# A decoder of attention, quantised feed-forward, Fourier attention and expert stages

A Trainium2 kernel in raw Bass, and a series of changes to it. Each change is traced through the code, then its result is given.

The kernel keeps 32 tiles of 128 rows in `k.x` and runs its stages over them, each with one step function per engine. `over_tiles` calls a step for t from 0, through a two-step loop with alternating parity, to a tail of `skew` extra steps, and `live(t, s)` lets a block work on tile t-s. In quantised_ffn, tensor fills the PSUM views HB, HT, XT and Y, scalar takes `ROUND` off again and applies the gelu, vector scales, rounds by adding `ROUND`, adds the residual and normalises, and gpsimd adds the bias `k.b2` and computes the reciprocal deviation. Buffers such as `k.wide`, `k.r` and `fs` have two slots chosen by tile parity, while `ht`, `k.xtq` and the PSUM views have one. In this stage counting semaphores order the engines: each scalar, vector or gpsimd instruction, and the last matmul or transpose of a block, adds 1 to its semaphore, and a consumer or a rewriter waits for the count of the tile concerned.

## The inputs

The reference program's inputs, by name, type and shape:

~~~text
x: float32 [64, 64, 256]
ctx_2048: float32 [64, 64, 256]
mask_BxSx4224_bf0: bool [64, 64, 528]
mask_BxSxS2_ff0: float32 [64, 64, 64]
L0_attn_Wq: float32 [256, 256]
L0_attn_bq: float32 [256]
L0_attn_Wk: float32 [256, 256]
L0_attn_bk: float32 [256]
L0_attn_Wv: float32 [256, 256]
L0_attn_bv: float32 [256]
L0_attn_Wo: float32 [256, 256]
L0_attn_bo: float32 [256]
L0_attn_slopes: float32 [16]
L0_xattn_wq: float32 [256, 256]
L0_xattn_wk: float32 [256, 256]
L0_xattn_wv: float32 [256, 256]
L0_xattn_wo: float32 [256, 256]
L0_ffn_W1: float32 [1024, 256]
L0_ffn_B1: float32 [1024]
L0_ffn_W2: float32 [256, 1024]
L0_ffn_B2: float32 [256]
L1_attn_W_q: float32 [256, 256]
L1_attn_W_kv: float32 [256, 256]
L1_attn_W_o: float32 [256, 256]
L1_xattn_wq: float32 [256, 256]
L1_xattn_bq: float32 [256]
L1_xattn_wk: float32 [256, 256]
L1_xattn_bk: float32 [256]
L1_xattn_wv: float32 [256, 256]
L1_xattn_bv: float32 [256]
L1_xattn_wo: float32 [256, 256]
L1_xattn_bo: float32 [256]
L1_ffn_Wr: float32 [256, 8]
L1_ffn_Wg: float32 [8, 256, 176]
L1_ffn_Wu: float32 [8, 256, 176]
L1_ffn_Wd: float32 [8, 176, 256]
L1_ffn_Sg: float32 [256, 704]
L1_ffn_Su: float32 [256, 704]
L1_ffn_Sd: float32 [704, 256]
L1_ffn_Wsg: float32 [256, 1]
~~~

## The kernel

This version passes the check below. Parts that the changes do not touch are left out, as marked.

~~~python
from contextlib import ExitStack
import numpy as np
import concourse.bass as bass
from concourse import mybir
from concourse.alu_op_type import AluOpType as ALU
F32 = mybir.dt.float32
BF16 = mybir.dt.bfloat16
ACT = mybir.ActivationFunctionType
X = mybir.AxisListType.X
XY = mybir.AxisListType.XY
ABSMAX = bass.bass_isa.ReduceOp.absmax
BATCH, SEQ, D = 64, 64, 256
P = 128
NT = BATCH * SEQ // P
KC = D // P
H, HD = 16, 16
HQ = 4
F1 = 1024
E8, FE, FS = 8, 176, 704
NU = E8 + FS // FE
FH = NU * FE
NH = -(-FH // P)
QMAX = 127.0
QEPS = 1e-8
EPS = 1e-5
ROUND = 1.5 * 2.0 ** 23
N_READY = 16
class Named:
    pass
def past(count):
    return not isinstance(count, int) or count > 0
# ... lines 32 to 36 left out
def over_tiles(eng, skew, step):
    lead = 6 if skew > 3 else 4
    for t in range(lead):
        step(t, t % 2)
    with eng.Fori(lead, NT - 1, 2) as i:
        step(i, 0)
        step(i + 1, 1)
    for t in range(NT, NT + skew):
        step(t, t % 2)
def landed(u, parity, n):
    return 8 * n * (u - parity) + 16 * n
def live(t, s):
    return not isinstance(t, int) or 0 <= t - s < NT
# ... lines 50 to 53 left out
def declare(nc, ctx, io):
    def sb(name, shape, dt=F32):
        return ctx.enter_context(nc.sbuf_tensor(name, shape, dt))
    k = Named()
    k.nc, k.io, k.sb = nc, io, sb
    k.sem = lambda name: ctx.enter_context(nc.semaphore(name))
    k.ps = ctx.enter_context(nc.psum_tensor("ps", [P, 8, 512], F32))
# ... lines 61 to 73 left out
    k.sc = sb("scores", [P, 2, H, SEQ])
    k.wide = k.sc[:].rearrange("p b h j -> p b (h j)")
    k.mx, k.ri = sb("row_max", [P, 2, H]), sb("row_inv", [P, H])
    k.pt = sb("probs_t", [P, 8, P])
# ... lines 78 to 86 left out
    k.rstd = sb("rstd", [P, 2, 1])
    k.ln_sum, k.ln_stats, k.ln_mv, k.ln_eps, k.ln_rstd, k.x_ready = (
        k.sem("ln_" + n) for n in ("sum", "stats", "mv", "eps", "rstd", "x_ready"))
    return k
def norm_stats(k, dve, ph, u, p):
    dve.wait_ge(k.ln_sum, ph * NT + u + 1)
    dve.bn_stats(k.bn[:, p, :], k.r[:, p, :]).then_inc(k.ln_stats, 1)
    apart(k, dve, ph * NT + u + 1)
    dve.wait_ge(k.ln_stats, ph * NT + u + 1)
    dve.bn_aggr(k.mv[:, p, :], k.bn[:, p, :]).then_inc(k.ln_mv, 1)
def norm_rstd(k, pool, ph, u, p):
    apart(k, pool, ph * NT + u + 1)
    pool.wait_ge(k.ln_mv, ph * NT + u + 1)
    pool.tensor_scalar(k.rstd[:, p, :], k.mv[:, p, 1:2], EPS, None, ALU.add).then_inc(k.ln_eps, 1)
    pool.wait_ge(k.ln_eps, ph * NT + u + 1)
    pool.tensor_tensor(k.rstd[:, p, :], k.rstd[:, p, :], k.half[:, 0:1], ALU.pow).then_inc(k.ln_rstd, 1)
def norm_apply(k, dve, ph, u, p, out):
    dve.wait_ge(k.ln_rstd, ph * NT + u + 1)
    dve.tensor_scalar(out, k.r[:, p, :], k.mv[:, p, 0:1], k.rstd[:, p, :], ALU.subtract,
                      ALU.mult).then_inc(k.x_ready, 1)
def setup(k):
# ... lines 108 to 121 left out
    k.c0 = {n: w("c0_" + n, [P, KC, D]) for n in ("wq", "wk", "wv", "wo")}
    k.w1q = sb("w1q", [P, KC, F1], BF16)
    k.w2q = sb("w2q", [P, F1 // P, D], BF16)
    k.b1, k.b2 = w("b1", [P, F1]), w("b2", [P, D])
    w1f = k.shared[:, 0:2048].rearrange("p (c n) -> p c n", c=KC)
    w2f = k.shared[:, 2048:4096].rearrange("p (c n) -> p c n", c=F1 // P)
    k.gmax, k.wscale = sb("gmax", [P, 2]), sb("wscale", [P, 2])
    amax, wrq = sb("amax", [P, 6]), sb("wrq", [P, 6])
# ... lines 130 to 156 left out
    NX = 8
# ... lines 158 to 175 left out
    def vector(e):
# ... lines 177 to 205 left out
        done(e.tensor_scalar(k.w1q[:], w1f, ROUND, None, ALU.subtract))
        done(e.tensor_scalar(k.w2q[:], w2f, ROUND, None, ALU.subtract))
        for j in range(2):
            e.wait_ge(s_tr, j + 1)
# ... lines 210 to 247 left out
    def scalar(e):
        e.wait_ge(s_ld, n_loads)
        e.wait_ge(k.w_done, N_READY)
    return {"sync": load, "gpsimd": pool, "vector": vector, "tensor": tensor, "scalar": scalar}
def heads_attention(k, ph, cross):
# ... lines 253 to 255 left out
    if not cross:
        k.heads = Named()
        (k.heads.kproj, k.heads.vproj, k.heads.q_out, k.heads.k_out, k.heads.v_out, k.heads.scored,
            k.heads.biased, k.heads.maxed, k.heads.shifted, k.heads.exped, k.heads.inverted,
            k.heads.turned, k.heads.p_a, k.heads.weighed, k.heads.o_norm, k.heads.o_turned,
            k.heads.ot_out, k.heads.y_done, k.heads.bias_in) = (
            k.sem("h_" + n) for n in ("kproj", "vproj", "q_out", "k_out", "v_out", "scored", "biased", "maxed",
            "shifted", "exped", "inverted", "turned", "p_a", "weighed", "o_norm", "o_turned",
            "ot_out", "y_done", "bias_in"))
    s = k.heads
    base = NT if cross else 0
# ... lines 267 to 271 left out
    S, PT, QK, V, O, Y = ps[:, 0:2, :], ps[:, 2:4, :], ps[:, 4, :], ps[:, 5, :], ps[:, 6, 0:272], ps[:, 7, :]
    O = O.rearrange("p (g n) -> p g n", g=8)
    OT, YY = Y[:, 0:D], Y[:, D:2 * D]
# ... lines 275 to 278 left out
        def step(t, p):
            if live(t, 0):
                if past(t - 1):
                    e.wait_ge(s.vproj, base + t - 1)
                if cross:
                    if past(t - 1):
                        e.wait_ge(s.scored, base + t - 1)
                    if past(t - 1):
                        e.wait_ge(s.biased, base + t - 1)
                e.dma_start(k.xt[:, p], io["ctx_t" if cross else "x_t"][t]).then_inc(loaded[p], 16)
                if cross:
                    e.wait_ge(k.q_ready, NT)
                    e.dma_start(k.qt[:, p], k.q_all[:, t]).then_inc(loaded[p], 16)
                    e.dma_start(k.msk[:, p], io["mask"][t]).then_inc(loaded[p], 16)
        over_tiles(e, 4, step)
    def tensor(e):
        def step(t, p):
# ... lines 296 to 311 left out
            if live(t, 3):
# ... lines 313 to 316 left out
                if past(b + t - 3):
                    e.wait_ge(k.ln_sum, b + t - 3)
                for c in range(KC):
                    m = e.transpose(OT[:, c * P:(c + 1) * P], k.on[:, c * P:(c + 1) * P], k.ident[:])
# ... lines 321 to 328 left out
            if live(t, 3):
                e.wait_ge(s.ot_out, base + t - 2)
                for c in range(KC):
                    m = e.matmul(YY, (k.xtq if cross else k.ot)[:, c, :], (k.c1_woq if cross else k.a0["wo"])[:, c, :],
                                 start=(c == 0), stop=(c == KC - 1))
                m.then_inc(s.y_done, 1)
            if live(t, 0):
                e.wait_ge(loaded[p], landed(t, p, n_in))
# ... lines 337 to 368 left out
    def scalar(e):
        def step(t, p):
            q = 1 - p
            if live(t, 3):
                e.wait_ge(s.o_turned, base + t - 2)
                if past(t - 3):
                    e.wait_ge(s.y_done, base + t - 3)
                if cross:
                    nc.scalar.activation(k.xtq[:], OT.rearrange("p (c n) -> p c n", c=KC), ACT.Copy,
# ... lines 378 to 409 left out
    def vector(e):
        def step(t, p):
# ... lines 412 to 424 left out
            if live(t, 4):
                norm_apply(k, e, ph, t - 4, p, k.x[:, t - 4, :])
            if live(t, 0):
                e.wait_ge(s.kproj, base + t + 1)
# ... lines 429 to 439 left out
            if live(t, 3):
                e.wait_ge(s.y_done, base + t - 2)
                e.wait_ge(s.bias_in, base + t - 2)
                if cross:
                    e.scalar_tensor_tensor(out=k.r[:, q, :], in0=YY, scalar=k.om[:, q, 1:2], in1=k.c1_so[:],
                                           op0=ALU.mult, op1=ALU.mult).then_inc(cs.y_scaled, 1)
                else:
                    e.tensor_tensor(k.r[:, q, :], YY, k.x[:, t - 3, :], ALU.add).then_inc(k.ln_sum, 1)
            if live(t, 2):
                e.wait_ge(s.inverted, base + t - 1)
# ... lines 450 to 454 left out
            if live(t, 3) and cross:
                e.wait_ge(cs.y_scaled, t - 2)
                e.tensor_tensor(k.r[:, q, :], k.r[:, q, :], k.x[:, t - 3, :], ALU.add).then_inc(k.ln_sum, 1)
            if live(t, 2) and cross:
                e.wait_ge(s.o_norm, base + t - 1)
# ... lines 460 to 467 left out
            if live(t, 3):
                norm_stats(k, e, ph, t - 3, q)
            if live(t, 2) and cross:
                e.wait_ge(cs.o_inv, t - 1)
                e.tensor_scalar(k.on[:], k.on[:], k.om[:, p, 2:3], ROUND, ALU.mult, ALU.add).then_inc(cs.o_out, 1)
        over_tiles(e, 4, step)
    def gpsimd(e):
        def step(t, p):
            q = 1 - p
            if live(t, 1):
                e.wait_ge(s.maxed, base + t)
                e.tensor_tensor(k.sc[:, q], k.sc[:, q], k.mx[:, q].unsqueeze(2).broadcast_to([P, H, SEQ]),
                                ALU.subtract).then_inc(s.shifted, 1)
            if live(t, 3):
                norm_rstd(k, e, ph, t - 3, q)
            if live(t, 0):
                if cross:
                    e.wait_ge(k.q_ready, NT)
                e.tensor_tensor(k.x[:, t, :], k.x[:, t, :], (k.c1_bo if cross else k.a0_bo)[:],
                                ALU.add).then_inc(s.bias_in, 1)
        over_tiles(e, 4, step)
    return {"sync": sync, "gpsimd": gpsimd, "vector": vector, "tensor": tensor, "scalar": scalar}
def quantised_queries(k, ph):
# ... lines 491 to 497 left out
    XT, Q, QT = ps[:, 0, 0:D], ps[:, 1, 0:D], ps[:, 2, 0:D]
    def vector(e):
        if past(b):
            e.wait_ge(k.x_ready, b)
        def step(t, p):
            q = 1 - p
            if live(t, 0):
                if past(t - 1):
                    e.wait_ge(s.rounded, t - 1)
                e.tensor_reduce(k.om[:, p, 0:1], k.x[:, t, :], X, ALU.max, apply_absolute_value=True).then_inc(s.maxed, 1)
                e.wait_ge(s.maxed, t + 1)
                if past(t - 1):
                    e.wait_ge(s.dequant, t - 1)
                e.tensor_scalar(k.om[:, p, 1:2], k.om[:, p, 0:1], 1.0 / QMAX, QEPS, ALU.mult,
                                ALU.max).then_inc(s.scaled, 1)
                e.wait_ge(s.scaled, t + 1)
                e.reciprocal(k.om[:, p, 2:3], k.om[:, p, 1:2]).then_inc(s.inverted, 1)
                e.wait_ge(s.inverted, t + 1)
                if past(t - 1):
                    e.wait_ge(s.turned, t - 1)
                e.tensor_scalar(k.xs[:, p, :], k.x[:, t, :], k.om[:, p, 2:3], ROUND, ALU.mult,
                                ALU.add).then_inc(s.rounded, 1)
            if live(t, 1):
                e.wait_ge(s.projected, t)
                if past(t - 2):
                    e.wait_ge(s.q_turned, t - 2)
                e.scalar_tensor_tensor(out=k.r[:, q, :], in0=Q, scalar=k.om[:, q, 1:2], in1=k.c1_sq[:],
                                       op0=ALU.mult, op1=ALU.mult).then_inc(s.dequant, 1)
                e.wait_ge(s.dequant, t)
                e.tensor_tensor(k.r[:, q, :], k.r[:, q, :], k.c1_bq[:], ALU.add).then_inc(s.q_rows, 1)
        over_tiles(e, 2, step)
    def tensor(e):
        def step(t, p):
            if live(t, 1):
                e.wait_ge(s.xt_out, t)
                if past(t - 1):
                    e.wait_ge(s.dequant, t - 1)
                for c in range(KC):
                    m = e.matmul(Q, k.xtq[:, c, :], k.c1_wqq[:, c, :], start=(c == 0), stop=(c == KC - 1))
                m.then_inc(s.projected, 1)
            if live(t, 0):
                e.wait_ge(s.rounded, t + 1)
                if past(t):
                    e.wait_ge(s.xt_out, t)
                for c in range(KC):
                    m = e.transpose(XT[:, c * P:(c + 1) * P], k.xs[:, p, c * P:(c + 1) * P], k.ident[:])
                m.then_inc(s.turned, 1)
            if live(t, 2):
                e.wait_ge(s.q_rows, t - 1)
                if past(t - 2):
                    e.wait_ge(k.q_ready, t - 2)
                for c in range(KC):
                    m = e.transpose(QT[:, c * P:(c + 1) * P], k.r[:, p, c * P:(c + 1) * P], k.ident[:])
                m.then_inc(s.q_turned, 1)
        over_tiles(e, 2, step)
        e.wait_ge(k.q_ready, NT)
    def scalar(e):
        def step(t, p):
            if live(t, 0):
                e.wait_ge(s.turned, t + 1)
                if past(t):
                    e.wait_ge(s.projected, t)
                nc.scalar.activation(k.xtq[:], XT.rearrange("p (c n) -> p c n", c=KC), ACT.Copy,
                                     bias=-ROUND).then_inc(s.xt_out, 1)
            if live(t, 2):
                e.wait_ge(s.q_turned, t - 1)
                nc.scalar.copy(k.q_all[:, t - 2], QT.rearrange("p (c n) -> p c n", c=KC)).then_inc(k.q_ready, 1)
        over_tiles(e, 2, step)
    return {"vector": vector, "tensor": tensor, "scalar": scalar}
def wide_attention(k, ph):
# ... lines 568 to 570 left out
    (s.x_turned, s.xt_out, s.qk, s.v, s.q_out, s.k_out, s.v_out, s.scored, s.maxed, s.negated,
        s.exped, s.inverted, s.turned, s.pt_out, s.weighed, s.o_out, s.y_done) = (
        k.sem("wa_" + n) for n in ("x_turned", "xt_out", "qk", "v", "q_out", "k_out", "v_out",
        "scored", "maxed", "negated", "exped", "inverted", "turned", "pt_out", "weighed", "o_out", "y_done"))
    s.staged = [k.sem("wa_staged_even"), k.sem("wa_staged_odd")]
    s.ctx = [k.sem("wa_ctx_even"), k.sem("wa_ctx_odd")]
# ... lines 577 to 581 left out
    XT, V, S, PT, O, Y = (ps[:, 0, 0:D], ps[:, 2, :], ps[:, 3, 0:P], ps[:, 4, 0:P], ps[:, 5, 0:D],
                          ps[:, 6, 0:D])
    QK = (ps[:, 1, 0:D], ps[:, 7, 0:D])
    W, SCALE = k.c0, D ** -0.5
# ... lines 586 to 588 left out
        def step(t, p):
            q = 1 - p
            if live(t, 0):
                stage_rows(k, e, t, p, s.staged, s.x_turned)
            if live(t, 1):
                if past(t - 2):
                    e.wait_ge(s.scored, t - 2)
                for c in range(KC):
                    e.dma_start(kk[:, q, c, :, 0, :], io["ctx_t"][t - 1, :, c, :, 0, :]).then_inc(s.ctx[q], 16)
                if past(t - 2):
                    e.wait_ge(s.weighed, t - 2)
                e.dma_start(vv[0:SEQ, q], io["ctx"][t - 1]).then_inc(s.ctx_v[q], 16)
        over_tiles(e, 4, step)
    def gpsimd(e):
        def step(t, p):
            if live(t, 3):
                norm_rstd(k, e, ph, t - 3, 1 - p)
        over_tiles(e, 4, step)
    def tensor(e):
        def step(t, p):
# ... lines 609 to 663 left out
            if live(t, 3):
                e.wait_ge(s.o_out, t - 2)
                if past(b + t - 3):
                    e.wait_ge(k.ln_sum, b + t - 3)
                for c in range(KC):
                    m = e.matmul(Y, k.ot[:, c, :], W["wo"][:, c, :], start=(c == 0), stop=(c == KC - 1))
                m.then_inc(s.y_done, 1)
        over_tiles(e, 4, step)
        e.wait_ge(k.x_ready, b + NT)
# ... lines 673 to 690 left out
                nc.scalar.copy(k.qt[:, 0], QK[0].rearrange("p (c n) -> p c n", c=KC)).then_inc(s.q_out, 1)
                e.wait_ge(s.v, t)
                if past(t - 2):
                    e.wait_ge(s.weighed, t - 2)
                nc.scalar.copy(vv[SEQ:P, q], V[SEQ:P, :].rearrange("p (b n) -> p b n", b=2)).then_inc(s.v_out, 1)
            if live(t, 0):
                e.wait_ge(s.x_turned, t + 1)
                if past(t):
                    e.wait_ge(s.v, t)
                nc.scalar.copy(k.xt1[:], XT.rearrange("p (c n) -> p c n", c=KC)).then_inc(s.xt_out, 1)
        over_tiles(e, 4, step)
    def vector(e):
        def step(t, p):
            q = 1 - p
            if live(t, 2):
                e.wait_ge(s.scored, t - 1)
                e.tensor_reduce(st[:, p, 0:1], S, X, ALU.max).then_inc(s.maxed, 1)
                e.wait_ge(s.maxed, t - 1)
                e.tensor_scalar(st[:, p, 1:2], st[:, p, 0:1], -SCALE, None, ALU.mult).then_inc(s.negated, 1)
            if live(t, 4):
                norm_apply(k, e, ph, t - 4, p, k.x[:, t - 4, :])
            if live(t, 3):
                e.wait_ge(s.exped, t - 2)
                e.reciprocal(st[:, q, 3:4], st[:, q, 2:3]).then_inc(s.inverted, 1)
            if live(t, 1):
                e.wait_ge(s.qk, t)
                if past(t - 2):
                    e.wait_ge(s.scored, t - 2)
                for c in range(KC):
                    m = e.tensor_copy(kk[:, q, c, :, 1, :], QK[1][:, c * P:(c + 1) * P].rearrange(
                        "p (b j) -> p b j", b=2))
                m.then_inc(s.k_out, 1)
            if live(t, 3):
                e.wait_ge(s.weighed, t - 2)
                if past(t - 3):
                    e.wait_ge(s.y_done, t - 3)
                e.tensor_copy(k.ot[:], O.rearrange("p (c n) -> p c n", c=KC)).then_inc(s.o_out, 1)
                e.wait_ge(s.y_done, t - 2)
                e.wait_ge(s.inverted, t - 2)
                e.scalar_tensor_tensor(out=k.r[:, q, :], in0=Y, scalar=st[:, q, 3:4], in1=k.x[:, t - 3, :],
                                       op0=ALU.mult, op1=ALU.add).then_inc(k.ln_sum, 1)
                norm_stats(k, e, ph, t - 3, q)
        over_tiles(e, 4, step)
    return {"sync": sync, "gpsimd": gpsimd, "vector": vector, "tensor": tensor, "scalar": scalar}
def quantised_ffn(k, ph):
    nc, ps = k.nc, k.ps
    b = ph * NT
    s = Named()
    (s.bias_in, s.maxed, s.inverted, s.scaled, s.out_scale, s.rounded, s.x_turned, s.xt_out, s.hidden, s.pre,
        s.gelu, s.h_max, s.h_inv, s.h_scale, s.h_out_scale, s.h_rounded, s.h_turned, s.ht_a, s.y_done) = (
        k.sem("ff_" + n) for n in ("bias_in", "maxed", "inverted", "scaled", "out_scale", "rounded", "x_turned",
        "xt_out", "hidden", "pre", "gelu", "h_max", "h_inv", "h_scale", "h_out_scale", "h_rounded", "h_turned",
        "ht_a", "y_done"))
    ht = k.shared[:, 3968:4480].bitcast(BF16).rearrange("p (c n) -> p c n", c=F1 // P)
    fs = k.sb("ffn_scales", [P, 2, 8])
    XT, HB, HT, Y = ps[:, 0, 0:D], ps[:, 1:3, :], ps[:, 3:5, :], ps[:, 5, 0:D]
    def gpsimd(e):
        def step(t, p):
            if live(t, 2):
                norm_rstd(k, e, ph, t - 2, p)
            if live(t, 0):
                e.wait_ge(s.rounded, t + 1)
                e.tensor_tensor(k.x[:, t, :], k.x[:, t, :], k.b2[:], ALU.add).then_inc(s.bias_in, 1)
        over_tiles(e, 2, step)
    def vector(e):
        if past(b):
            e.wait_ge(k.x_ready, b)
        def step(t, p):
            q = 1 - p
            if live(t, 1):
                e.wait_ge(s.hidden, t)
                e.wait_ge(s.out_scale, t)
                if past(t - 2):
                    e.wait_ge(s.h_turned, t - 2)
                e.scalar_tensor_tensor(out=k.wide[:, q], in0=HB.rearrange("p b n -> p (b n)"),
                                       scalar=fs[:, q, 2:3], in1=k.b1[:], op0=ALU.mult,
                                       op1=ALU.add).then_inc(s.pre, 1)
            if live(t, 0):
                e.tensor_reduce(fs[:, p, 0:1], k.x[:, t, :], X, ALU.max, apply_absolute_value=True).then_inc(s.maxed, 1)
            if live(t, 3):
                norm_apply(k, e, ph, t - 3, q, k.x[:, t - 3, :])
            if live(t, 0):
                e.wait_ge(s.maxed, t + 1)
                e.reciprocal(fs[:, p, 1:2], fs[:, p, 0:1]).then_inc(s.inverted, 1)
                e.tensor_scalar(fs[:, p, 2:3], fs[:, p, 0:1], k.wscale[:, 0:1], None, ALU.mult).then_inc(s.out_scale, 1)
                e.wait_ge(s.inverted, t + 1)
                e.tensor_scalar(fs[:, p, 3:4], fs[:, p, 1:2], QMAX, None, ALU.mult).then_inc(s.scaled, 1)
                e.wait_ge(s.scaled, t + 1)
                if past(t - 1):
                    e.wait_ge(s.x_turned, t - 1)
                e.tensor_scalar(k.xs[:, p, :], k.x[:, t, :], fs[:, p, 3:4], ROUND, ALU.mult,
                                ALU.add).then_inc(s.rounded, 1)
            if live(t, 1):
                e.wait_ge(s.gelu, t)
                e.tensor_reduce(fs[:, q, 4:5], k.wide[:, q], X, ALU.max, apply_absolute_value=True).then_inc(s.h_max, 1)
            if live(t, 2):
                e.wait_ge(s.y_done, t - 1)
                e.wait_ge(s.bias_in, t - 1)
                e.wait_ge(s.h_out_scale, t - 1)
                e.scalar_tensor_tensor(out=k.r[:, p, :], in0=Y, scalar=fs[:, p, 6:7], in1=k.x[:, t - 2, :],
                                       op0=ALU.mult, op1=ALU.add).then_inc(k.ln_sum, 1)
            if live(t, 1):
                e.wait_ge(s.h_max, t)
                e.reciprocal(fs[:, q, 5:6], fs[:, q, 4:5]).then_inc(s.h_inv, 1)
                e.tensor_scalar(fs[:, q, 6:7], fs[:, q, 4:5], k.wscale[:, 1:2], None, ALU.mult).then_inc(s.h_out_scale, 1)
                e.wait_ge(s.h_inv, t)
                e.tensor_scalar(fs[:, q, 7:8], fs[:, q, 5:6], QMAX, None, ALU.mult).then_inc(s.h_scale, 1)
            if live(t, 2):
                norm_stats(k, e, ph, t - 2, p)
            if live(t, 1):
                e.wait_ge(s.h_scale, t)
                e.tensor_scalar(k.wide[:, q], k.wide[:, q], fs[:, q, 7:8], ROUND, ALU.mult,
                                ALU.add).then_inc(s.h_rounded, 1)
        over_tiles(e, 3, step)
    def tensor(e):
        def step(t, p):
            q = 1 - p
            if live(t, 1):
                e.wait_ge(s.xt_out, t)
                if past(t - 1):
                    e.wait_ge(s.pre, t - 1)
                for n in range(2):
                    for c in range(KC):
                        m = e.matmul(HB[:, n, :], k.xtq[:, c, :], k.w1q[:, c, n * 512:(n + 1) * 512],
                                     start=(c == 0), stop=(c == KC - 1))
                m.then_inc(s.hidden, 1)
            if live(t, 2):
                e.wait_ge(s.h_rounded, t - 1)
                if past(t - 2):
                    e.wait_ge(s.ht_a, t - 2)
                for n in range(F1 // P):
                    m = e.transpose(HT[:, n // 4, n % 4 * P:(n % 4 + 1) * P], k.wide[:, p, n * P:(n + 1) * P],
                                    k.ident[:])
                m.then_inc(s.h_turned, 1)
            if live(t, 0):
                e.wait_ge(s.rounded, t + 1)
                if past(t):
                    e.wait_ge(s.xt_out, t)
                for c in range(KC):
                    m = e.transpose(XT[:, c * P:(c + 1) * P], k.xs[:, p, c * P:(c + 1) * P], k.ident[:])
                m.then_inc(s.x_turned, 1)
            if live(t, 2):
                e.wait_ge(s.ht_a, t - 1)
                if past(b + t - 2):
                    e.wait_ge(k.ln_sum, b + t - 2)
                for n in range(F1 // P):
                    m = e.matmul(Y, ht[:, n, :], k.w2q[:, n, :], start=(n == 0), stop=(n == F1 // P - 1))
                m.then_inc(s.y_done, 1)
        over_tiles(e, 2, step)
        e.wait_ge(k.x_ready, b + NT)
    def scalar(e):
        def step(t, p):
            q = 1 - p
            if live(t, 2):
                e.wait_ge(s.h_turned, t - 1)
                if past(t - 2):
                    e.wait_ge(s.y_done, t - 2)
                nc.scalar.activation(ht, HT.rearrange("p b (n i) -> p (b n) i", n=4), ACT.Copy,
                                     bias=-ROUND).then_inc(s.ht_a, 1)
            if live(t, 1):
                e.wait_ge(s.pre, t)
                nc.scalar.activation(k.wide[:, q], k.wide[:, q], ACT.Gelu_apprx_tanh).then_inc(s.gelu, 1)
            if live(t, 0):
                e.wait_ge(s.x_turned, t + 1)
                if past(t):
                    e.wait_ge(s.hidden, t)
                nc.scalar.activation(k.xtq[:], XT.rearrange("p (c n) -> p c n", c=KC), ACT.Copy,
                                     bias=-ROUND).then_inc(s.xt_out, 1)
        over_tiles(e, 2, step)
    return {"gpsimd": gpsimd, "vector": vector, "tensor": tensor, "scalar": scalar}
def fourier_attention(k, ph):
    nc, ps = k.nc, k.ps
    b = ph * NT
    s = Named()
    (s.x_turned, s.xt_out, s.projected, s.squared, s.norm2, s.root, s.inv, s.normed, s.q_turned, s.qt_out,
        s.cumulated, s.p_main, s.p_cross, s.p_sum, s.y_done) = (
        k.sem("fa_" + n) for n in ("x_turned", "xt_out", "projected", "squared", "norm2", "root", "inv",
        "normed", "q_turned", "qt_out", "cumulated", "p_main", "p_cross", "p_sum", "y_done"))
    n2 = k.sb("norms", [P, 2, 2 * H])
    qk = k.shared[:, 2304:3328].rearrange("p (q n) -> p q n", q=2)
    pr = k.shared[:, 3328:4096].rearrange("p (q c n) -> p q c n", q=2, c=3)
    cr = k.shared[:, 4096:4352].rearrange("p (c n) -> p c n", c=2)
    sq = k.wide[:, 0, 0:2 * D]
    s.staged = [k.sem("fa_staged_even"), k.sem("fa_staged_odd")]
    XT, QT, C, Y = ps[:, 0, 0:D], ps[:, 2, 0:D], ps[:, 3, 0:D], ps[:, 4, 0:D]
    A = (ps[:, 1, :], ps[:, 5, :])
    def sync(e):
        if past(b):
            e.wait_ge(k.x_ready, b)
        def step(t, p):
            if live(t, 0):
                stage_rows(k, e, t, p, s.staged, s.x_turned)
        over_tiles(e, 4, step)
    def gpsimd(e):
        def step(t, p):
            q = 1 - p
            if live(t, 2):
                e.wait_ge(s.p_cross, 2 * (t - 1))
                if past(t - 3):
                    e.wait_ge(s.y_done, t - 3)
                e.tensor_tensor(pr[:, p, 2, :], cr[:, 0, :], cr[:, 1, :], ALU.add).then_inc(s.p_sum, 1)
            if live(t, 3):
                norm_rstd(k, e, ph, t - 3, q)
        over_tiles(e, 4, step)
    def tensor(e):
        def step(t, p):
            q = 1 - p
            if live(t, 1):
                e.wait_ge(s.xt_out, t)
                if past(t - 2):
                    e.wait_ge(s.normed, t - 2)
                for i in range(KC):
                    m = e.matmul(A[q], k.xt1[:, i, :], k.f_in[:, i, :], start=(i == 0), stop=(i == KC - 1))
                m.then_inc(s.projected, 1)
            if live(t, 0):
                e.wait_ge(s.staged[p], landed(t, p, 1))
                if past(t):
                    e.wait_ge(s.xt_out, t)
                for c in range(KC):
                    m = e.transpose(XT[:, c * P:(c + 1) * P], k.xs[:, p, c * P:(c + 1) * P], k.ident[:])
                m.then_inc(s.x_turned, 1)
            if live(t, 2):
                e.wait_ge(s.normed, t - 1)
                if past(t - 2):
                    e.wait_ge(s.qt_out, t - 2)
                if past(2 * (t - 2)):
                    e.wait_ge(s.p_cross, 2 * (t - 2))
                if past(t - 2):
                    e.wait_ge(s.p_main, t - 2)
                for c in range(KC):
                    m = e.transpose(QT[:, c * P:(c + 1) * P], qk[:, p, c * P:(c + 1) * P], k.ident[:])
                m.then_inc(s.q_turned, 1)
                for c in range(KC):
                    m = e.matmul(C[:, c * P:(c + 1) * P], qk[:, p, D + c * P:D + (c + 1) * P], k.tri[:],
                                 start=True, stop=True)
                m.then_inc(s.cumulated, 1)
            if live(t, 3):
                e.wait_ge(s.p_main, t - 2)
                e.wait_ge(s.p_sum, t - 2)
                if past(b + t - 3):
                    e.wait_ge(k.ln_sum, b + t - 3)
                for c in range(3):
                    m = e.matmul(Y, pr[:, q, c, :], k.f_out[:, c, :], start=(c == 0), stop=(c == 2))
                m.then_inc(s.y_done, 1)
        over_tiles(e, 4, step)
        e.wait_ge(k.x_ready, b + NT)
    def scalar(e):
        def step(t, p):
            q = 1 - p
            if live(t, 1):
                e.wait_ge(s.projected, t)
                if past(t - 1):
                    e.wait_ge(s.norm2, t - 1)
                nc.scalar.activation(sq, A[q], ACT.Square).then_inc(s.squared, 1)
            if live(t, 0):
                e.wait_ge(s.x_turned, t + 1)
                if past(t):
                    e.wait_ge(s.projected, t)
                nc.scalar.copy(k.xt1[:], XT.rearrange("p (c n) -> p c n", c=KC)).then_inc(s.xt_out, 1)
            if live(t, 1):
                e.wait_ge(s.norm2, t)
                nc.scalar.activation(n2[:, q], n2[:, q], ACT.Sqrt).then_inc(s.root, 1)
            if live(t, 2):
                e.wait_ge(s.q_turned, t - 1)
                if past(t - 2):
                    e.wait_ge(s.p_main, t - 2)
                if past(2 * (t - 2)):
                    e.wait_ge(s.p_cross, 2 * (t - 2))
                nc.scalar.copy(k.qt[:, 0], QT.rearrange("p (c n) -> p c n", c=KC)).then_inc(s.qt_out, 1)
        over_tiles(e, 4, step)
    def vector(e):
        def step(t, p):
            q = 1 - p
            if live(t, 4):
                norm_apply(k, e, ph, t - 4, p, k.x[:, t - 4, :])
            if live(t, 1):
                e.wait_ge(s.squared, t)
                e.tensor_reduce(n2[:, q].rearrange("p (s h) -> p s h", s=2),
                                sq.rearrange("p (s r h) -> p s h r", s=2, h=H), X, ALU.add).then_inc(s.norm2, 1)
            if live(t, 2):
                e.wait_ge(s.qt_out, t - 1)
                e.wait_ge(s.cumulated, t - 1)
                if past(t - 3):
                    e.wait_ge(s.y_done, t - 3)
                if past(t - 2):
                    e.wait_ge(s.p_sum, t - 2)
                e.tensor_tensor(cr[:, 0, :], k.qt[:, 0, 0, :], C[:, P:D], ALU.mult).then_inc(s.p_cross, 1)
                e.tensor_tensor(cr[:, 1, :], k.qt[:, 0, 1, :], C[:, 0:P], ALU.mult).then_inc(s.p_cross, 1)
                e.tensor_tensor(pr[:, p, 0:2, :], k.qt[:, 0], C.rearrange("p (c n) -> p c n", c=2),
                                ALU.mult).then_inc(s.p_main, 1)
            if live(t, 1):
                e.wait_ge(s.root, t)
                e.reciprocal(n2[:, q], n2[:, q]).then_inc(s.inv, 1)
                e.wait_ge(s.inv, t)
                if past(t - 2):
                    e.wait_ge(s.cumulated, t - 2)
                inv = n2[:, q].rearrange("p (s h) -> p s h", s=2).unsqueeze(2).broadcast_to([P, 2, 16, H])
                e.tensor_tensor(qk[:, q].rearrange("p (s r h) -> p s r h", s=2, h=H),
                                A[q].rearrange("p (s r h) -> p s r h", s=2, h=H), inv, ALU.mult).then_inc(s.normed, 1)
            if live(t, 3):
                e.wait_ge(s.y_done, t - 2)
                e.tensor_tensor(k.r[:, q, :], Y, k.x[:, t - 3, :], ALU.add).then_inc(k.ln_sum, 1)
                norm_stats(k, e, ph, t - 3, q)
        over_tiles(e, 4, step)
    return {"sync": sync, "gpsimd": gpsimd, "vector": vector, "tensor": tensor, "scalar": scalar}
def router(k, ph):
    nc, sb, ps = k.nc, k.sb, k.ps
    b = ph * NT
    s = Named()
    (s.x_turned, s.xt_out, s.logit, s.exped) = (
        k.sem("ro_" + n) for n in ("x_turned", "xt_out", "logit", "exped"))
    s.logged, s.chain, k.coef_ready = k.sem("ro_logged"), k.sem("ro_chain"), k.sem("coef_ready")
    s.staged = [k.sem("ro_staged_even"), k.sem("ro_staged_odd")]
    NE = E8 + 1
    lg = sb("logits", [P, NT, NE])
    k.coef = sb("coef", [P, NT, NE])
    w8 = [k.wide[:, i // 2, 256 * (i % 2):256 * (i % 2) + 256].rearrange("p (t e) -> p t e", e=E8) for i in range(4)]
    m1, rank = sb("router_max", [P, NT]), k.rank
    XT, L = ps[:, 0, 0:D], ps[:, 1, 0:NE]
    xt = (k.xt1, k.ot)
    def sync(e):
        if past(b):
            e.wait_ge(k.x_ready, b)
        def step(t, p):
            if live(t, 0):
                stage_rows(k, e, t, p, s.staged, s.x_turned)
        over_tiles(e, 1, step)
    def tensor(e):
        def step(t, p):
            q = 1 - p
            if live(t, 0):
                e.wait_ge(s.staged[p], landed(t, p, 1))
                if past(t):
                    e.wait_ge(s.xt_out, t)
                for c in range(KC):
                    m = e.transpose(XT[:, c * P:(c + 1) * P], k.xs[:, p, c * P:(c + 1) * P], k.ident[:])
                m.then_inc(s.x_turned, 1)
            if live(t, 1):
                e.wait_ge(s.xt_out, t)
                if past(t - 1):
                    e.wait_ge(s.logged, t - 1)
                for i in range(KC):
                    m = e.matmul(L, xt[q][:, i, :], k.wr[:, i, :], start=(i == 0), stop=(i == KC - 1))
                m.then_inc(s.logit, 1)
        over_tiles(e, 1, step)
        e.wait_ge(s.logged, NT)
    def scalar(e):
        def step(t, p):
            if live(t, 0):
                e.wait_ge(s.x_turned, t + 1)
                if past(t - 1):
                    e.wait_ge(s.logit, t - 1)
                nc.scalar.copy(xt[p][:], XT.rearrange("p (c n) -> p c n", c=KC)).then_inc(s.xt_out, 1)
        over_tiles(e, 1, step)
        e.wait_ge(s.chain, 2)
        nc.scalar.activation(w8[0], w8[0], ACT.Exp).then_inc(s.exped, 1)
        nc.scalar.activation(k.coef[:, :, E8], lg[:, :, E8], ACT.Exp, scale=-1.0).then_inc(s.exped, 1)
    def vector(e):
# ... lines 1049 to 1053 left out
        def step(t, p):
            if live(t, 0):
                e.wait_ge(s.logit, t + 1)
                e.tensor_copy(lg[:, t, :], L).then_inc(s.logged, 1)
        over_tiles(e, 1, step)
        e.wait_ge(s.logged, NT)
        wide = [P, NT, E8]
        m = m1[:].unsqueeze(2).broadcast_to(wide)
        by_rank = rank[:].unsqueeze(1).broadcast_to(wide)
        pr, w, one, two = w8
        link(e.tensor_reduce(m1[:], lg[:, :, 0:E8], X, ALU.max))
# ... lines 1065 to 1083 left out
def experts(k, ph):
# ... lines 1085 to 1096 left out
    XT, Y = ps[:, 0, 0:D], ps[:, 7, 0:D]
    GU = [ps[:, 1:3, :], ps[:, 3:5, :]]
    HT = [ps[:, 5, :], ps[:, 6, :]]
    PAIRS, GROUPS = NU // 2, -(-NH // 4)
    chunks = [[(n, min(P, FH - n * P)) for n in range(4 * g, min(4 * g + 4, NH))] for g in range(GROUPS)]
    h, ht = k.h_rows, k.h_t
    xt = (k.xt1, k.ot)
    def gpsimd(e):
        def step(t, p):
            if live(t, 2):
                norm_rstd(k, e, ph, t - 2, p)
        over_tiles(e, 3, step)
    def tensor(e):
        def step(t, p):
            q = 1 - p
            for j in range(PAIRS):
# ... lines 1113 to 1129 left out
                if live(t, 2) and j >= 1:
                    g = j - 1
                    e.wait_ge(s.ht_out, GROUPS * (t - 2) + g + 1)
                    if g == 0:
                        if past(b + t - 2):
                            e.wait_ge(k.ln_sum, b + t - 2)
                    for n, rows in chunks[g]:
                        m = e.matmul(Y, ht[0:rows, n, :], k.dn[0:rows, n, :], start=(n == 0), stop=(n == NH - 1))
                    m.then_inc(s.down, 1)
                if live(t, 2) and j < GROUPS:
# ... lines 1140 to 1148 left out
    def scalar(e):
        def step(t, p):
            for j in range(PAIRS):
                if live(t, 1):
                    e.wait_ge(s.gate_up, PAIRS * (t - 1) + j + 1)
                    if past(NU * (t - 1) + 2 * j - 2):
                        e.wait_ge(s.hidden, NU * (t - 1) + 2 * j - 2)
                    nc.scalar.activation(act[:, j % 2], GU[j % 2][:, :, 0:FE], ACT.Silu).then_inc(s.silu, 1)
                if live(t, 0) and j == 2:
                    e.wait_ge(s.x_turned, t + 1)
                    if past(PAIRS * (t - 1)):
                        e.wait_ge(s.gate_up, PAIRS * (t - 1))
                    nc.scalar.copy(xt[p][:], XT.rearrange("p (c n) -> p c n", c=KC)).then_inc(s.xt_out, 1)
                if live(t, 2) and j < GROUPS:
                    e.wait_ge(s.h_turned, GROUPS * (t - 2) + j + 1)
                    if past(GROUPS * (t - 3) + j + 1):
                        e.wait_ge(s.down, GROUPS * (t - 3) + j + 1)
                    n0, nn, rows = chunks[j][0][0], len(chunks[j]), chunks[j][0][1]
                    nc.scalar.copy(ht[0:rows, n0:n0 + nn, :], HT[j % 2][0:rows, 0:nn * P].rearrange(
                        "p (n i) -> p n i", n=nn)).then_inc(s.ht_out, 1)
        over_tiles(e, 3, step)
    def vector(e):
        def step(t, p):
            q = 1 - p
            for j in range(PAIRS):
                if live(t, 1):
                    e.wait_ge(s.silu, PAIRS * (t - 1) + j + 1)
                    if j == 0:
                        e.wait_ge(s.coef_in[q], landed(t - 1, q, 1))
                        if past(GROUPS * (t - 2)):
                            e.wait_ge(s.h_turned, GROUPS * (t - 2))
                    for u in range(2):
                        unit = 2 * j + u
                        e.scalar_tensor_tensor(out=h[:, q, unit * FE:(unit + 1) * FE], in0=act[:, j % 2, u, :],
                                               scalar=co[:, q, min(unit, E8):min(unit, E8) + 1],
                                               in1=GU[j % 2][:, u, FE:2 * FE], op0=ALU.mult,
                                               op1=ALU.mult).then_inc(s.hidden, 1)
                if live(t, 3) and j == 0:
                    if past(t - 4):
                        e.wait_ge(s.stored[q], landed(t - 5, q, 1))
                    norm_apply(k, e, ph, t - 3, q, out[:, q, :])
            if live(t, 2):
                e.wait_ge(s.down, GROUPS * (t - 1))
                e.tensor_tensor(k.r[:, p, :], Y, k.x[:, t - 2, :], ALU.add).then_inc(k.ln_sum, 1)
                norm_stats(k, e, ph, t - 2, p)
        over_tiles(e, 4, step)
    def sync(e):
        e.wait_ge(k.coef_ready, 1)
        def step(t, p):
            q = 1 - p
            if live(t, 0):
                stage_rows(k, e, t, p, s.staged, s.x_turned)
                if past(NU * (t - 1)):
                    e.wait_ge(s.hidden, NU * (t - 1))
                e.dma_start(co[:, p], k.coef[:, t, :]).then_inc(s.coef_in[p], 16)
            if live(t, 3):
                e.wait_ge(k.x_ready, b + t - 2)
                e.dma_start(io["out"][t - 3], out[:, q, :]).then_inc(s.stored[q], 16)
# ... lines 1207 to 1210 left out
STAGES = 7
# ... lines 1212 to 1246 left out
def constants():
    i = np.arange(P)
    c = {"ident": np.eye(P), "mask4": (i[:, None] // HD) % HQ == np.arange(HQ)[None],
# ... lines 1250 to 1252 left out
         "rank": np.tile(E8 - np.arange(E8), (P, 1))}
# ... lines 1254 to 1269 left out
    def wt(w):
        return w.T.reshape(-1, P, w.shape[0]).transpose(1, 0, 2)
    def nat(w):
        return w.reshape(-1, P, w.shape[1]).transpose(1, 0, 2)
    def col(v):
        return v.reshape(-1, P).T
# ... lines 1276 to 1308 left out
def kernel(**inputs):
# ... lines 1310 to 1313 left out
    io = {n: nc.dram_tensor(f"in_{n}", a.shape, mybir.dt.from_np(a.dtype), kind="ExternalInput").ap()
          for n, a in arrays.items()}
    io["out"] = nc.dram_tensor("out_0", (NT, P, D), F32, kind="ExternalOutput").ap()
# ... lines 1317 to 1320 left out
~~~

## The check

Each version is built for the chip and then run in the instruction-level simulator with its race detector on. The run must end, and the outputs must be finite and agree with the reference within bounds. A version can fail by a data race (a PSUM bank conflict among them), a semaphore race, a deadlock, NaN or inf, wrong values, a read of memory that it has not written, or a refusal by the build. The simulator fills memory that was never written with NaN and refuses most reads of bytes that still belong to an earlier tile.

## Change 1, to the kernel above

~~~diff
--- before.py
+++ after.py
@@ -746,12 +746,12 @@
     XT, HB, HT, Y = ps[:, 0, 0:D], ps[:, 1:3, :], ps[:, 3:5, :], ps[:, 5, 0:D]
     def gpsimd(e):
         def step(t, p):
-            if live(t, 2):
-                norm_rstd(k, e, ph, t - 2, p)
+            if live(t, 3):
+                norm_rstd(k, e, ph, t - 3, 1 - p)
             if live(t, 0):
                 e.wait_ge(s.rounded, t + 1)
                 e.tensor_tensor(k.x[:, t, :], k.x[:, t, :], k.b2[:], ALU.add).then_inc(s.bias_in, 1)
-        over_tiles(e, 2, step)
+        over_tiles(e, 4, step)
     def vector(e):
         if past(b):
             e.wait_ge(k.x_ready, b)
@@ -767,8 +767,8 @@
                                        op1=ALU.add).then_inc(s.pre, 1)
             if live(t, 0):
                 e.tensor_reduce(fs[:, p, 0:1], k.x[:, t, :], X, ALU.max, apply_absolute_value=True).then_inc(s.maxed, 1)
-            if live(t, 3):
-                norm_apply(k, e, ph, t - 3, q, k.x[:, t - 3, :])
+            if live(t, 4):
+                norm_apply(k, e, ph, t - 4, p, k.x[:, t - 4, :])
             if live(t, 0):
                 e.wait_ge(s.maxed, t + 1)
                 e.reciprocal(fs[:, p, 1:2], fs[:, p, 0:1]).then_inc(s.inverted, 1)
@@ -783,25 +783,27 @@
             if live(t, 1):
                 e.wait_ge(s.gelu, t)
                 e.tensor_reduce(fs[:, q, 4:5], k.wide[:, q], X, ALU.max, apply_absolute_value=True).then_inc(s.h_max, 1)
-            if live(t, 2):
-                e.wait_ge(s.y_done, t - 1)
-                e.wait_ge(s.bias_in, t - 1)
-                e.wait_ge(s.h_out_scale, t - 1)
-                e.scalar_tensor_tensor(out=k.r[:, p, :], in0=Y, scalar=fs[:, p, 6:7], in1=k.x[:, t - 2, :],
+            if live(t, 3):
+                e.wait_ge(s.y_done, t - 2)
+                e.wait_ge(s.bias_in, t - 2)
+                e.wait_ge(s.h_out_scale, t - 2)
+                e.scalar_tensor_tensor(out=k.r[:, q, :], in0=Y, scalar=fs[:, q, 6:7], in1=k.x[:, t - 3, :],
                                        op0=ALU.mult, op1=ALU.add).then_inc(k.ln_sum, 1)
             if live(t, 1):
                 e.wait_ge(s.h_max, t)
                 e.reciprocal(fs[:, q, 5:6], fs[:, q, 4:5]).then_inc(s.h_inv, 1)
+                if past(t - 2):
+                    e.wait_ge(k.ln_sum, b + t - 2)
                 e.tensor_scalar(fs[:, q, 6:7], fs[:, q, 4:5], k.wscale[:, 1:2], None, ALU.mult).then_inc(s.h_out_scale, 1)
                 e.wait_ge(s.h_inv, t)
                 e.tensor_scalar(fs[:, q, 7:8], fs[:, q, 5:6], QMAX, None, ALU.mult).then_inc(s.h_scale, 1)
-            if live(t, 2):
-                norm_stats(k, e, ph, t - 2, p)
+            if live(t, 3):
+                norm_stats(k, e, ph, t - 3, q)
             if live(t, 1):
                 e.wait_ge(s.h_scale, t)
                 e.tensor_scalar(k.wide[:, q], k.wide[:, q], fs[:, q, 7:8], ROUND, ALU.mult,
                                 ALU.add).then_inc(s.h_rounded, 1)
-        over_tiles(e, 3, step)
+        over_tiles(e, 4, step)
     def tensor(e):
         def step(t, p):
             q = 1 - p
@@ -841,22 +843,22 @@
     def scalar(e):
         def step(t, p):
             q = 1 - p
+            if live(t, 1):
+                e.wait_ge(s.pre, t)
+                nc.scalar.activation(k.wide[:, q], k.wide[:, q], ACT.Gelu_apprx_tanh).then_inc(s.gelu, 1)
             if live(t, 2):
                 e.wait_ge(s.h_turned, t - 1)
                 if past(t - 2):
                     e.wait_ge(s.y_done, t - 2)
                 nc.scalar.activation(ht, HT.rearrange("p b (n i) -> p (b n) i", n=4), ACT.Copy,
                                      bias=-ROUND).then_inc(s.ht_a, 1)
-            if live(t, 1):
-                e.wait_ge(s.pre, t)
-                nc.scalar.activation(k.wide[:, q], k.wide[:, q], ACT.Gelu_apprx_tanh).then_inc(s.gelu, 1)
             if live(t, 0):
                 e.wait_ge(s.x_turned, t + 1)
                 if past(t):
                     e.wait_ge(s.hidden, t)
                 nc.scalar.activation(k.xtq[:], XT.rearrange("p (c n) -> p c n", c=KC), ACT.Copy,
                                      bias=-ROUND).then_inc(s.xt_out, 1)
-        over_tiles(e, 2, step)
+        over_tiles(e, 4, step)
     return {"gpsimd": gpsimd, "vector": vector, "tensor": tensor, "scalar": scalar}
 def fourier_attention(k, ph):
     nc, ps = k.nc, k.ps
@@ -961,8 +963,6 @@
     def vector(e):
         def step(t, p):
             q = 1 - p
-            if live(t, 4):
-                norm_apply(k, e, ph, t - 4, p, k.x[:, t - 4, :])
             if live(t, 1):
                 e.wait_ge(s.squared, t)
                 e.tensor_reduce(n2[:, q].rearrange("p (s h) -> p s h", s=2),
@@ -978,6 +978,8 @@
                 e.tensor_tensor(cr[:, 1, :], k.qt[:, 0, 1, :], C[:, 0:P], ALU.mult).then_inc(s.p_cross, 1)
                 e.tensor_tensor(pr[:, p, 0:2, :], k.qt[:, 0], C.rearrange("p (c n) -> p c n", c=2),
                                 ALU.mult).then_inc(s.p_main, 1)
+            if live(t, 4):
+                norm_apply(k, e, ph, t - 4, p, k.x[:, t - 4, :])
             if live(t, 1):
                 e.wait_ge(s.root, t)
                 e.reciprocal(n2[:, q], n2[:, q]).then_inc(s.inv, 1)
~~~

The change delays quantised_ffn's residual, statistics and norm_apply by one step, puts the gelu before the ht copy, and moves norm_apply later in fourier_attention's vector step. Two things are to be checked: whether fs[:, q, 6:7] is rewritten only after the residual of tile t-3 has read it, and whether the reordered waits among vector, gpsimd, tensor and scalar can all be met.

`fs[:, q, 6:7]` holds the scale of tile t-3 when vector's step t begins, and tile t-1 has the same parity. The residual reads it and brings `k.ln_sum` to b+t-2. The write for tile t-1 follows in the same step behind `e.wait_ge(k.ln_sum, b + t - 2)`. Its guard `past(t - 2)` is true from t=3, the first step with a residual, so the write follows the completed read.

Vector's `s.hidden` at t needs `s.xt_out` at t and `s.pre` at t-1, both from step t-1. `s.gelu` at t needs, beyond scalar's step t-1, only `s.pre` at t, since the gelu now leads scalar's step. `s.y_done` at t-2 comes from tensor's step t-1 and `s.bias_in` at t-2 from gpsimd's step t-3. Tensor's Y for tile t-2 waits for `k.ln_sum` at b+t-2, whose residual in vector's step t needs from tensor only what is issued ahead of that Y. In both stages `norm_apply` for tile t-4 in step t needs gpsimd's step t-1, fed by vector's step t-1. No circle closes.

Verdict: it passes the check.

Result: the version passed the check.

## Change 2, on top of change 1

~~~diff
--- before.py
+++ after.py
@@ -746,8 +746,8 @@
     XT, HB, HT, Y = ps[:, 0, 0:D], ps[:, 1:3, :], ps[:, 3:5, :], ps[:, 5, 0:D]
     def gpsimd(e):
         def step(t, p):
-            if live(t, 3):
-                norm_rstd(k, e, ph, t - 3, 1 - p)
+            if live(t, 2):
+                norm_rstd(k, e, ph, t - 2, p)
             if live(t, 0):
                 e.wait_ge(s.rounded, t + 1)
                 e.tensor_tensor(k.x[:, t, :], k.x[:, t, :], k.b2[:], ALU.add).then_inc(s.bias_in, 1)
@@ -816,6 +816,13 @@
                         m = e.matmul(HB[:, n, :], k.xtq[:, c, :], k.w1q[:, c, n * 512:(n + 1) * 512],
                                      start=(c == 0), stop=(c == KC - 1))
                 m.then_inc(s.hidden, 1)
+            if live(t, 3):
+                e.wait_ge(s.ht_a, t - 2)
+                if past(b + t - 3):
+                    e.wait_ge(k.ln_sum, b + t - 3)
+                for n in range(F1 // P):
+                    m = e.matmul(Y, ht[:, n, :], k.w2q[:, n, :], start=(n == 0), stop=(n == F1 // P - 1))
+                m.then_inc(s.y_done, 1)
             if live(t, 2):
                 e.wait_ge(s.h_rounded, t - 1)
                 if past(t - 2):
@@ -831,14 +838,7 @@
                 for c in range(KC):
                     m = e.transpose(XT[:, c * P:(c + 1) * P], k.xs[:, p, c * P:(c + 1) * P], k.ident[:])
                 m.then_inc(s.x_turned, 1)
-            if live(t, 2):
-                e.wait_ge(s.ht_a, t - 1)
-                if past(b + t - 2):
-                    e.wait_ge(k.ln_sum, b + t - 2)
-                for n in range(F1 // P):
-                    m = e.matmul(Y, ht[:, n, :], k.w2q[:, n, :], start=(n == 0), stop=(n == F1 // P - 1))
-                m.then_inc(s.y_done, 1)
-        over_tiles(e, 2, step)
+        over_tiles(e, 4, step)
         e.wait_ge(k.x_ready, b + NT)
     def scalar(e):
         def step(t, p):
~~~

In quantised_ffn, gpsimd calls norm_rstd for tile t-2 instead of t-3, and tensor issues the Y matmuls three steps behind, before the HT transposes. Two things are to be checked: whether gpsimd's wait on k.ln_mv can be met without vector needing a s.bias_in increment queued behind it, and whether ht and Y are reused only after their readers finish.

gpsimd's step t waits in `norm_rstd(k, e, ph, t - 2, p)` for `k.ln_mv` at b+t-1, which vector's `norm_stats` gives in step t+1. The bias add of tile t is queued behind that wait. Vector's residual in step t+1 is for tile t-2 and needs `s.bias_in` at t-1, an increment of gpsimd's step t-2. That earlier step waited for the statistics of tile t-4, from vector's step t-1. The needed increment is therefore two gpsimd steps ahead of the wait, and `norm_apply` for tile t-4 in vector's step t uses that same gpsimd step.

Tensor's step t issues Y for tile t-3 after `s.ht_a` at t-2 and `k.ln_sum` at b+t-3. The second count is the residual that read tile t-4 out of Y, and both come from step t-1. This Y meets vector's wait for `s.y_done` at t-2 in step t. Scalar rewrites `ht` for tile t-2 after the same count, so after tile t-3's last matmul. Skew 4 brings tensor to t=34 for tile 31.

Verdict: it passes the check.

Result: the version passed the check.

## Change 3, on top of change 2

~~~diff
--- before.py
+++ after.py
@@ -746,8 +746,8 @@
     XT, HB, HT, Y = ps[:, 0, 0:D], ps[:, 1:3, :], ps[:, 3:5, :], ps[:, 5, 0:D]
     def gpsimd(e):
         def step(t, p):
-            if live(t, 2):
-                norm_rstd(k, e, ph, t - 2, p)
+            if live(t, 3):
+                norm_rstd(k, e, ph, t - 3, 1 - p)
             if live(t, 0):
                 e.wait_ge(s.rounded, t + 1)
                 e.tensor_tensor(k.x[:, t, :], k.x[:, t, :], k.b2[:], ALU.add).then_inc(s.bias_in, 1)
@@ -843,22 +843,22 @@
     def scalar(e):
         def step(t, p):
             q = 1 - p
-            if live(t, 1):
-                e.wait_ge(s.pre, t)
-                nc.scalar.activation(k.wide[:, q], k.wide[:, q], ACT.Gelu_apprx_tanh).then_inc(s.gelu, 1)
             if live(t, 2):
                 e.wait_ge(s.h_turned, t - 1)
                 if past(t - 2):
                     e.wait_ge(s.y_done, t - 2)
                 nc.scalar.activation(ht, HT.rearrange("p b (n i) -> p (b n) i", n=4), ACT.Copy,
                                      bias=-ROUND).then_inc(s.ht_a, 1)
+            if live(t, 1):
+                e.wait_ge(s.pre, t)
+                nc.scalar.activation(k.wide[:, q], k.wide[:, q], ACT.Gelu_apprx_tanh).then_inc(s.gelu, 1)
             if live(t, 0):
                 e.wait_ge(s.x_turned, t + 1)
                 if past(t):
                     e.wait_ge(s.hidden, t)
                 nc.scalar.activation(k.xtq[:], XT.rearrange("p (c n) -> p c n", c=KC), ACT.Copy,
                                      bias=-ROUND).then_inc(s.xt_out, 1)
-        over_tiles(e, 4, step)
+        over_tiles(e, 2, step)
     return {"gpsimd": gpsimd, "vector": vector, "tensor": tensor, "scalar": scalar}
 def fourier_attention(k, ph):
     nc, ps = k.nc, k.ps
~~~

In quantised_ffn, gpsimd calls norm_rstd for tile t-3 in slot 1 - p, and scalar runs the gelu after the ht copy with skew 2. Two things are to be checked: whether norm_rstd uses the k.mv and k.rstd slot that vector uses for that tile, and whether scalar's waits before the gelu can be met while vector awaits s.gelu.

Vector's step t calls `norm_stats(k, e, ph, t - 3, q)` with q equal to 1 - p, and gpsimd now calls `norm_rstd` for tile t-3 in slot 1 - p. One step later `norm_apply` takes tile t-3 in that step's p, which is the same slot of `k.mv` and `k.rstd`. gpsimd's `k.ln_mv` at b+t-2 comes from vector's step t, whose residual needs `s.bias_in` at t-2, given in gpsimd's step t-3. Skew 4 covers tile 31 at t=34.

Vector issues `s.pre` at t before it waits for `s.gelu` at t. Scalar first needs `s.h_turned` at t-1 and `s.y_done` at t-2, both from tensor's step t. There HB needs `s.xt_out` at t and `s.pre` at t-1, Y needs `s.ht_a` at t-2 and `k.ln_sum` at b+t-3, and HT needs `s.h_rounded` at t-1. All of these come from step t-1 of scalar or vector, so the copy and then the gelu can run. The leading gelu block is removed, so `s.gelu` rises once per tile, and skew 2 reaches t=33 for tile 31's copy.

Verdict: it passes the check.

Result: the version passed the check.
